# A change to a kernel

A Trainium2 kernel in raw Bass. Each change is traced through the code before it is run; then its result is given, and at the end why.

## The inputs

The reference program's inputs, by name, type and shape:

~~~text
x: float32 [3125, 32]
src: int32 [53125]
dst: int32 [53125]
edge_attr_10: float32 [53125, 10]
edge_attr_16: float32 [53125, 16]
edge_attr_3: float32 [53125, 3]
edge_weight: float32 [53125]
edge_weight1: float32 [53125, 1]
L0_gnn_W1m: float32 [80, 64]
L0_gnn_b1m: float32 [64]
L0_gnn_W2m: float32 [64, 32]
L0_gnn_b2m: float32 [32]
L0_gnn_W1u: float32 [64, 64]
L0_gnn_b1u: float32 [64]
L0_gnn_W2u: float32 [64, 32]
L0_gnn_b2u: float32 [32]
L1_gnn_Wl: float32 [3, 32, 256]
L1_gnn_bl: float32 [3, 256]
L1_gnn_Wr: float32 [3, 32, 256]
L1_gnn_br: float32 [3, 256]
L1_gnn_att: float32 [3, 8, 32]
L1_gnn_conv_bias: float32 [3, 32]
L1_gnn_bn_gamma: float32 [3, 32]
L1_gnn_bn_beta: float32 [3, 32]
L2_gnn_W1: float32 [10, 16]
L2_gnn_W2: float32 [16, 896]
L3_gnn_W1: float32 [3, 32, 32]
L3_gnn_bias1: float32 [32]
L3_gnn_gamma1: float32 [32]
L3_gnn_beta1: float32 [32]
L3_gnn_W2: float32 [3, 32, 32]
L3_gnn_bias2: float32 [32]
L3_gnn_gamma2: float32 [32]
L3_gnn_beta2: float32 [32]
~~~

## The kernel

This version passes the check below. Parts that the changes do not touch are left out, as marked.

~~~python
import concourse.bass as bass
from concourse import mybir
from concourse.alu_op_type import AluOpType as ALU
from contextlib import ExitStack
import itertools
import numpy as np
F32, I32, BF16, U8, F16 = mybir.dt.float32, mybir.dt.int32, mybir.dt.bfloat16, mybir.dt.uint8, mybir.dt.float16
ACT = mybir.ActivationFunctionType
AX = mybir.AxisListType
N, D, E = 3125, 32, 53125
PN, BN = 125, 25
R, J, W = 16, 1, 128
Q, G = 4, 4
C = -(-E // (R * W))
RW = C * W
EP = R * RW
T = R * J
FW = G * W
H = 8
DS = D + H
SR, ZD = EP + 128 * BN, 7
BIG = 1.0e30
# ... lines 23 to 27 left out
G1, G2 = 7, 4
NB = G1 * G2
def went(n, back=0):
    return n + 1 + CREDIT - back
def after(eng, sem, count):
    if count > 0:
        eng.wait_ge(sem, count)
class Mem:
    pass
class Step:
    def __init__(self, nc, name):
        self.nc, self.name, self.stack, self.semaphores = nc, name, ExitStack(), []
# ... lines 40 to 48 left out
    def sb(self, name, shape, dt=F32):
        return self.stack.enter_context(self.nc.sbuf_tensor(f"{self.name}_{name}", shape, dt))
    def ps(self, name, shape, dt=F32):
        return self.stack.enter_context(self.nc.psum_tensor(f"{self.name}_ps_{name}", shape, dt))
# ... lines 53 to 58 left out
def allocate(nc, ctx, a):
    m = Mem()
    def sb(name, shape, dt):
        return ctx.enter_context(nc.sbuf_tensor(name, shape, dt))
    m.ident = sb("ident", [128, 128], F32)
    m.keep = sb("keep", [128, G, RW], U8)
# ... lines 65 to 67 left out
    m.last = sb("last_edge", [128, BN], I32)
# ... lines 69 to 75 left out
    m.rows = sb("last_rows", [128, BN, D], F32)
    m.ones = sb("ones_over_n", [PN, PN], F32)
    m.table = nc.dram_tensor("node_table", [N, D], F32).ap()
    m.starts = nc.dram_tensor("starts_dram", [SR, DS], F32).ap()
    m.wide = nc.dram_tensor("node_wide_table", [N, DS], F32).ap()
# ... lines 81 to 84 left out
    m.grp_n = nc.dram_tensor("group_natural", [C, Q, FW], F16).ap()
    m.plc_n = nc.dram_tensor("place_natural", [C, Q, FW], BF16).ap()
    m.ew_n = nc.dram_tensor("weight_natural", [C, Q, FW], F32).ap()
    m.groups = sb("pick_groups", [PN, G1], F32)
    m.place = sb("pick_place", [128, 1], F32)
    m.stack = sb("pick_stack", [128, D], F32)
    m.a = a
    return m
def link(eng, sem, count, ins):
    count[0] += 1
    ins.then_inc(sem, 1)
    eng.wait_ge(sem, count[0])
def graph_step(nc, m):
    a = m.a
    with Step(nc, "graph") as st:
        sb = st.sb
# ... lines 101 to 131 left out
        groups = [list(range(b, min(b + 4, BN))) for b in range(0, BN, 4)]
# ... lines 133 to 174 left out
            def step(ins):
                link(dve, s["chain"], n, ins)
# ... lines 177 to 263 left out
def links_step(nc, m):
    BLOCKS = [(b, min(128, C * T - b)) for b in range(0, C * T, 128)]
    with Step(nc, "links") as st:
        sb = st.sb
        s = st.sems("chain", "ordered", "turned", "copied", "stored")
        src, hi, grp = sb("src", [128, C * T]), sb("hi", [128, C * T]), sb("grp", [128, C * T])
# ... lines 270 to 276 left out
            def step(ins):
                link(dve, s["chain"], n, ins)
# ... lines 279 to 308 left out
        def _(sp):
            for v, to in enumerate((m.ew_n, m.grp_n, m.plc_n)):
                rows = to.rearrange("c q (g w) -> (c q g) w", w=W)
# ... lines 312 to 315 left out
def norm_step(nc, m, name):
    with Step(nc, name) as st:
# ... lines 318 to 325 left out
            def step(ins):
                link(dve, s["chain"], n, ins)
# ... lines 328 to 340 left out
        @block.scalar
# ... lines 342 to 347 stand in the diff
        border = st.sb("border", [R, DS])
# ... lines 349 to 353 left out
        def _(sp):
            sp.dma_start(m.table.rearrange("(p b) f -> p (b f)", b=BN), m.h[:, :]).then_inc(s["table_stored"], 16)
# ... lines 356 to 374 left out
def collect_step(nc, m, name, sums, rows, to=None):
# ... lines 376 to 407 left out
        last = dve.tensor_tensor_scan(to[:, g, :], m.keep[:, g, c * W:(c + 1) * W], new[:, g, :], before[:, g, W - 1:W],
                                      ALU.mult, ALU.add)
# ... lines 410 to 412 left out
        eng.sem_inc(s[n], CREDIT)
# ... lines 414 to 425 stand in the diff
        xs = [sb(f"xs{k}", [128, G, W]) for k in range(2)]
        xd = [sb(f"xd{k}", [128, G, W]) for k in range(2)]
        hid = [sb(f"hid{k}", [128, 2, FW]) for k in range(2)]
        msg = [sb(f"msg{k}", [128, G, W]) for k in range(2)]
        sc = [sb(f"sc{k}", [128, G, W]) for k in range(2)]
        ob = [sb(f"ob{k}", [128, R * D]) for k in range(2)]
        w1s, w1d = sb("w1s", [128, 2, 128]), sb("w1d", [128, 2, 128])
        w1e = sb("w1e", [Q * 16, 2, 128])
# ... lines 434 to 439 stand in the diff
        ps_m = ps("m", [128, FW])
        ps_s = ps("s", [128, G, 128])
        block = st.block()
        n_w = 4 * Q + 2 + Q
        @block.sync
        def _(sp):
            def load(c):
                k = c % DEEP
                after(sp, s["dst_turned"], c - DEEP + 1)
                sp.dma_start(starts[k][:, :, :], m.starts_chunks[c]).then_inc(s[f"starts_loaded{k}"], 16)
# ... lines 450 to 455 stand in the diff
                p, rr = q // 2, q % 2
# ... lines 457 to 461 left out
            for rr in range(2):
# ... lines 463 to 473 stand in the diff
        def _(pool):
            pool.memset(w1s[:, :, :], 0.0)
# ... lines 476 to 487 stand in the diff
            for t in range(C + 2):
                if t < C:
                    act.wait_ge(s["src_turned"], t + 1)
                    after(act, s["u_made"], t - 1)
                    act.activation(xs[t % 2][:, :, :], ps_xs[:, :, :], ACT.Copy).then_inc(s["src_copied"], 1)
# ... lines 493 to 499 left out
                if 0 <= t - 2 < C:
# ... lines 501 to 505 left out
                    act.wait_ge(s["sums_turned"], c + 1)
                    after(act, s[f"sums_stored{c % 2}"], 16 * (c // 2))
# ... lines 508 to 520 stand in the diff
                for g in range(G):
                    last = pe.transpose(ps_xd[:, g, :], starts[k][:, g * Q:(g + 1) * Q, :].rearrange("p q f -> p (q f)"), m.ident[:, :])
                last.then_inc(s["dst_turned"], 1)
            def hidden(c):
                k = c % DEEP
                pe.wait_ge(s["src_copied"], c + 1)
# ... lines 527 to 539 left out
            def sums(c):
                pe.wait_ge(s["msg_scanned"], c + 1)
                after(pe, s["sums_copied"], c)
# ... lines 543 to 559 stand in the diff
            for t in range(C + 2):
# ... lines 561 to 565 left out
                if 0 <= t - 2 < C:
                    c = t - 2
                    dve.wait_ge(s["msg_ready"], c + 1)
# ... lines 569 to 574 stand in the diff
    with Step(nc, "mp_update") as st:
        sb = st.sb
        ps = st.ps
        s = st.sems("w_loaded", "joined", "transposed", "copied", "hidden_made", "hidden_ready", "out_made", "added", "bias_added")
# ... lines 579 to 587 left out
        ps_o = ps("ps_o", [PN, 2, 512])
        groups = [list(range(g, min(g + GB, BN))) for g in range(0, BN, GB)]
# ... lines 590 to 669 left out
          .then_inc(s["stat_out"], 1)
# ... lines 671 to 677 stand in the diff
    g.keep_pen = st.sb("keep_pen", [128, RW], BF16)
# ... lines 679 to 687 left out
    g.rep = st.sb("rep", [3 * Q * H, 2, Q, 128], BF16)
    g.logits = st.sb("logits", [128, RW])
    g.top = st.sb("top", [128, RW + 1])
    g.lse = st.sb("lse", [128, RW])
    g.h_t = st.sb("h_t", [D, BN, PN])
    g.rows = st.sb("rows", [128, BN, DS])
# ... lines 694 to 697 left out
def gat_prepare_step(nc, m, g):
    with Step(nc, "gat_prepare") as st:
# ... lines 700 to 714 left out
            def step(ins):
                link(dve, s["chain"], n, ins)
# ... lines 717 to 744 left out
        def _(pe):
            pe.wait_ge(s["head_ready"], 1)
            pe.transpose(ps_h[:, :], g.of_head[:, :], m.ident[:, :]).then_inc(s["head_t_made"], 1)
            pe.wait_ge(s["flags_ready"], 1)
            pe.matmul(ps_f[:, :, :], g.of_head[:, :], flags[:, :, :], start=True, stop=True).then_inc(s["flags_small"], 1)
# ... lines 750 to 765 stand in the diff
# ... lines 766 to 768 left out
        own = sb("own", [128, W])
        high = sb("high", [128, W])
        prev = sb("prev", [128, W])
# ... lines 772 to 780 stand in the diff
# ... lines 781 to 783 left out
# ... lines 784 to 800 stand in the diff
        def _(sp):
            def load(c):
                k = c % DEEP
# ... lines 804 to 817 stand in the diff
            sp.dma_start(att[:, :], a.att[layer].rearrange("h o -> (h o)").partition_broadcast(128)).then_inc(s["w_loaded"], 16)
            for half in range(2):
                sp.dma_start(attc[:, half:half + 1], a.att[layer].rearrange("(t h) o -> t (h o)", t=2)[half].unsqueeze(1),
# ... lines 821 to 825 left out
            for v, b in enumerate((a.bl[layer].rearrange("(h o) -> h o", h=H), a.br[layer].rearrange("(h o) -> h o", h=H), a.att[layer])):
# ... lines 827 to 852 stand in the diff
                act.wait_ge(s["src_turned"], c + 1)
                after(act, s[f"values_stored{c % DEEP}"], 16 * (c // DEEP))
                after(act, s["logits_made"], c - DEEP + 1)
                act.activation(xs[c % DEEP][:, :, :], ps_xs[:, :, :], ACT.Copy).then_inc(s["src_copied"], 1)
# ... lines 857 to 863 left out
            def raise_(c):
                act.wait_ge(s["args_ready"], c + 1)
                after(act, s["summed"], c - 1)
                act.activation(exps[c % 2][:, :, :], args[c % 2][:, :, :], ACT.Exp).then_inc(s["exps_made"], 1)
# ... lines 868 to 878 left out
        def _(pe):
            def take_in(c):
# ... lines 881 to 883 left out
# ... lines 884 to 912 stand in the diff
# ... lines 913 to 917 left out
                for q in range(Q):
                    pe.matmul(ps_u[q][:, :, :], wr[32 * q:32 * q + 32, 128 * half:128 * half + 128],
                              xd[c % 2][32 * q:32 * q + 32, :, :], start=False, stop=True).then_inc(s["u_made"], 1)
# ... lines 921 to 927 stand in the diff
                    pe.matmul(ps_l[32 * j:32 * j + 32, 0:W], lin_d[:, :], xd[c % 2][:, j, :], start=False, stop=False)
                for t in range(2 * Q):
                    pe.wait_ge(s["u_bent"], 2 * Q * c + t + 1)
                    for j in range(G):
# ... lines 932 to 986 stand in the diff
# ... lines 987 to 989 left out
            dve.wait_ge(s["w_loaded"], 16 * n_w)
# ... lines 991 to 1013 left out
            def soften(c):
                cs = slice(c * W, (c + 1) * W)
# ... lines 1016 to 1022 stand in the diff
                step(dve.tensor_tensor(prev[:, :], g.top[:, cs], g.keep_pen[:, cs], ALU.add))
                step(dve.tensor_tensor(prev[:, :], prev[:, :], own[:, :], ALU.max))
                after(dve, s["exps_made"], c - 1)
                dve.tensor_tensor(args[c % 2][:, 0, :], prev[:, :], g.top[:, now], ALU.subtract)
                dve.tensor_tensor(args[c % 2][:, 1, :], g.logits[:, cs], g.top[:, now], ALU.subtract).then_inc(s["args_ready"], 1)
            def add_up(c):
                cs = slice(c * W, (c + 1) * W)
                ex = exps[c % 2]
                dve.wait_ge(s["exps_made"], c + 1)
                step(dve.tensor_tensor(kept[:, :], ex[:, 0, :], g.keep[:, cs], ALU.mult))
                step(dve.tensor_tensor(begun[:, :], ex[:, 0, :], kept[:, :], ALU.subtract))
                step(dve.tensor_tensor(begun[:, :], begun[:, :], ex[:, 1, :], ALU.add))
                step(dve.tensor_tensor_scan(g.lse[:, cs], kept[:, :], begun[:, :], 0.0 if c == 0 else g.lse[:, c * W - 1:c * W],
# ... lines 1036 to 1050 stand in the diff
            add_up(C - 1)
def gat_softmax_step(nc, m, g, layer):
    with Step(nc, f"gat_softmax{layer}") as st:
        sb, ps = st.sb, st.ps
# ... lines 1055 to 1092 left out
        def _(dve):
            n = [0]
            def step(ins):
                link(dve, s["chain"], n, ins)
# ... lines 1097 to 1144 left out
            step(dve.scalar_tensor_tensor(g.lse[:, :], g.head_pen[:, :], carry[:, 1:2], g.lse[:, :], ALU.add, ALU.max))
def gat_messages_step(nc, m, g, layer):
    a = m.a
# ... lines 1148 to 1154 stand in the diff
                    "first_made", "rest_made", "second_made", "third_made", "parts_moved0", "parts_moved1", "y_made", "y_copied",
                    "spread", "spread_copied", "own_turned", "own_copied", "weighted", "weighted_pool", "heads_added", "scanned", "sums_turned", "sums_copied",
                    "sums_stored0", "sums_stored1")
        xs = [sb(f"values{k}", [128, G, W]) for k in range(DEEP)]
        parts = [sb(f"parts{k}", [128, 3, PW], BF16) for k in range(2)]
        al = [sb(f"spread{k}", [3 * Q * H, G, PW], BF16) for k in range(2)]
        y = [sb(f"y{t}", [128, FW]) for t in range(2 * Q)]
        wx = [sb(f"weighted{t}", [128, FW]) for t in range(2 * Q)]
        sc = [sb(f"sc{k}", [128, G, W]) for k in range(2)]
# ... lines 1164 to 1175 stand in the diff
            return t in (2, 6)
        def by_vector(c, t):
# ... lines 1178 to 1185 stand in the diff
                    eng.wait_ge(s["weighted_pool"], by_pool(c, t))
                else:
                    eng.wait_ge(s["weighted"], by_vector(c, t))
# ... lines 1189 to 1195 left out
        def _(sp):
# ... lines 1197 to 1200 left out
            def move(p):
                k, w = p % 2, columns(p)
                if p >= 2:
                    sp.wait_ge(s["spread"], (PIECES[p - 2][0] + PIECES[p - 2][1]) * NT)
# ... lines 1205 to 1216 left out
            for c in range(C):
# ... lines 1218 to 1220 left out
                if c >= 1:
                    sp.wait_ge(s["sums_copied"], c)
                    sp.dma_start(g.sums_chunks[c - 1], ob[(c - 1) % 2][:, :, :].rearrange("p r f -> p (r f)")).then_inc(s[f"sums_stored{(c - 1) % 2}"], 16)
                if c + DEEP < C:
                    load(c + DEEP)
            sp.wait_ge(s["sums_copied"], C)
            sp.dma_start(g.sums_chunks[C - 1], ob[(C - 1) % 2][:, :, :].rearrange("p r f -> p (r f)")).then_inc(s[f"sums_stored{(C - 1) % 2}"], 16)
# ... lines 1228 to 1230 left out
        def _(pe):
            def project(c, half):
                if half == 0:
                    pe.wait_ge(s[f"values_loaded{c % DEEP}"], 16 * (c // DEEP + 1))
                for q in range(Q):
# ... lines 1236 to 1266 stand in the diff
                for q in range(Q):
                    t = half * Q + q
                    wait_weighted(pe, c, t)
                    last = pe.matmul(ps_m[32 * q:32 * q + 32, :, :], g.mean[:, :], wx[t][:, :], start=(half == 0), stop=(half == 1))
# ... lines 1271 to 1280 stand in the diff
            for c in range(C):
# ... lines 1282 to 1299 left out
        def _(dve):
            def shifted(p):
                w = columns(p)
                dve.tensor_tensor(weights(p), weights(p), g.lse[:, PIECES[p][0] * W:PIECES[p][0] * W + w], ALU.subtract).then_inc(s["shifted"], 1)
            def rest(p):
                k, w = p % 2, columns(p)
                dve.wait_ge(s["first_made"], p + 1)
                dve.tensor_tensor(weights(p), weights(p), parts[k][:, 0, 0:w], ALU.subtract).then_inc(s["rest_made"], 1)
            def third(p):
                k, w = p % 2, columns(p)
# ... lines 1310 to 1319 stand in the diff
                after(dve, s["scanned"], c)
                scan_groups(dve, m, sc[c % 2], ps_m, sc[1 - c % 2], c).then_inc(s["scanned"], 1)
            for p in range(2):
                shifted(p)
            dve.memset(sc[1][:, :, :], 0.0).then_inc(s["state_zeroed"], 1)
# ... lines 1325 to 1343 left out
        def _(act):
            def raise_(p):
# ... lines 1346 to 1350 left out
                act.activation(parts[k][:, 0, 0:w], weights(p), ACT.Copy).then_inc(s["first_made"], 1)
            def second(p):
                k, w = p % 2, columns(p)
                act.wait_ge(s["rest_made"], p + 1)
                act.activation(parts[k][:, 1, 0:w], weights(p), ACT.Copy).then_inc(s["second_made"], 1)
            def take_y(c, t):
                act.wait_ge(s["y_made"], c * NT + t + 1)
# ... lines 1358 to 1374 stand in the diff
                second(p)
# ... lines 1376 to 1402 left out
def gat_self_step(nc, m, g, layer):
    a = m.a
    GB = 4
    groups = [list(range(b, min(b + GB, BN))) for b in range(0, BN, GB)]
    with Step(nc, f"gat_self{layer}") as st:
        sb, ps = st.sb, st.ps
# ... lines 1409 to 1416 left out
        ps_u = ps("u", [128, 4, 512])
        ps_l = ps("l", [PN, BN, H])
# ... lines 1419 to 1488 left out
def gat_norm_step(nc, m, g, layer):
    a = m.a
    with Step(nc, f"gat_norm{layer}") as st:
        sb = st.sb
        s = st.sems("w_loaded", "v_made", "v_used", "own_shifted", "own_made", *bn_sems())
# ... lines 1494 to 1497 left out
        weighted = sb("weighted", [PN, 2, 2, H * D])
# ... lines 1499 to 1513 left out
            def step(ins):
                link(dve, s["chain"], n, ins)
# ... lines 1516 to 1583 left out
        last = dve.tensor_tensor_scan(to[:, g, :], m.keep[:, g, bass.ds(c * W, W)], new[:, g, :], before[:, g, W - 1:W],
                                      ALU.mult, ALU.add)
# ... lines 1586 to 1595 left out
        last = pe.transpose(ps_s[:, j, :], sc[k][:, j, :], m.ident[:, :])
# ... lines 1597 to 1607 left out
UP = 112
# ... lines 1609 to 1623 left out
        sb, ps = st.sb, st.ps
# ... lines 1625 to 1692 left out
            def step(ins):
                link(dve, s["chain"], n, ins)
# ... lines 1695 to 1713 left out
    DEEP = 4
    with Step(nc, "equi_edges") as st:
        sb, ps = st.sb, st.ps
        s = st.sems("ids_copied", "src_rows0", "src_rows1", "starts_loaded0", "starts_loaded1", "dst_turned", "x_scanned", "pool_turn", *tail_sems(), "state_zeroed", "x_back", "a_copied", "x_left", "projected", "a_ready",
                    "a_transposed", "at_copied", "pad_zeroed", "g_made", "g_weighed", "g_halved", "g_added", "acted", "spread", "ftr_ready", "chain")
        rows = [sb(f"rows{k}", [128, R, D]) for k in range(2)]
# ... lines 1720 to 1724 left out
        at = [sb(f"inputs_t{k}", [UP, Q, 128]) for k in range(2)]
        prod = [sb(f"prod{k}", [128, K2 * OUT2]) for k in range(DEEP)]
# ... lines 1727 to 1731 left out
        sc = [sb(f"sc{k}", [128, G, W]) for k in range(2)]
        ob = [sb(f"ob{k}", [128, R * D]) for k in range(2)]
# ... lines 1734 to 1737 left out
        ps_s = ps("s", [128, G, 128])
# ... lines 1739 to 2018 left out
        sb, ps = st.sb, st.ps
# ... lines 2020 to 2023 left out
        rows = [sb(f"rows{k}", [128, R, D]) for k in range(2)]
        wrows = [sb(f"wrows{k}", [128, R, D]) for k in range(2)]
        grp = [sb(f"grp{k}", [PN, Q, FW], F16) for k in range(2)]
        plc = [sb(f"plc{k}", [128, Q, FW], BF16) for k in range(2)]
        wts = [sb(f"wts{k}", [128, FW]) for k in range(2)]
        mask = [sb(f"mask{b}", [PN, Q, FW], BF16) for b in range(G1)]
        prod = [sb(f"prod{q}", [128, FW]) for q in range(Q)]
        msg = sb("msg", [128, G, W])
        sc = [sb(f"sc{k}", [128, G, W]) for k in range(2)]
        ob = [sb(f"ob{k}", [128, R * D]) for k in range(2)]
        rest = sb("rest", [PN, BN * D])
        ps_p = ps("p", [128, Q, FW])
        ps_r = ps("r", [128, G, W])
        ps_g = ps("g", [128, G, W])
        ps_s = [ps(f"s{k}", [128, G, 128]) for k in range(2)]
# ... lines 2039 to 2084 left out
            link(dve, s["part_made"], n, dve.tensor_copy(parts[0], x))
            link(dve, s["part_made"], n, dve.tensor_tensor(rest3, x, parts[0], ALU.subtract))
            link(dve, s["part_made"], n, dve.tensor_copy(parts[1], rest3))
            dve.tensor_tensor(parts[2], rest3, parts[1], ALU.subtract).then_inc(s["table_made"], 1)
# ... lines 2089 to 2099 left out
            def select(i, q):
                if q == 0:
                    dve.wait_ge(s[f"places_loaded{i % 2}"], 16 * (i // 2 + 1))
                    after(dve, s["reduced"], i)
                dve.wait_ge(s["picked"], i * Q + q + 1)
                dve.scalar_tensor_tensor(prod[q][:, :], plc[i % 2][:, q, :], m.place[:, 0:1], ps_p[:, q, :],
                                         ALU.is_equal, ALU.mult).then_inc(s["selected"], 1)
# ... lines 2107 to 2147 left out
            def pick(i, b):
                pe.wait_ge(s["mask_made"], i * G1 + b + 1)
                for q in range(Q):
                    if b == 0:
                        after(pe, s["selected"], (i - 1) * Q + q + 1)
                    for v in range(3):
                        last = pe.matmul(ps_p[:, q, :], table[:, v, b * 128:(b + 1) * 128], mask[b][:, q, :],
                                         start=(b == 0 and v == 0), stop=(b == G1 - 1 and v == 2))
                    if b == G1 - 1:
                        last.then_inc(s["picked"], 1)
                if b < G1 - 1:
                    last.then_inc(s["mask_used"], 1)
# ... lines 2160 to 2197 left out
        sb, ps = st.sb, st.ps
        s = st.sems("w_loaded", "transposed", "copied", "mixed", *bn_sems())
# ... lines 2200 to 2206 left out
        ps_o = ps("o", [PN, 2, 512])
        groups = [list(range(t, min(t + 4, BN))) for t in range(0, BN, 4)]
# ... lines 2209 to 2235 left out
            def step(ins):
                link(dve, s["chain"], n, ins)
# ... lines 2238 to 2259 left out
        table = st.sb("pick_table", [PN, 3, NB * D], BF16)
# ... lines 2261 to 2334 left out
~~~

## The check

Each version is built for the chip and then run in the instruction-level simulator with its race detector on. The run must end, and the outputs must be finite and agree with the reference within bounds. A version can fail by a data race, a semaphore race, a deadlock, NaN or inf, wrong values, a read of memory that it has not written, or a refusal by the build. The simulator fills memory that was never written with NaN and refuses most reads of bytes that still belong to an earlier tile.

## Change 1, to the kernel above

~~~diff
--- before.py
+++ after.py
@@ -342,6 +342,7 @@
         def _(act):
             act.wait_ge(s["var_ready"], 1)
             act.activation(var[:, :], var[:, :], ACT.Sqrt).then_inc(s["std_ready"], 1)
+PERIOD = 4
 def publish_step(nc, m, name):
     with Step(nc, name) as st:
         s = st.sems("rows_ready", "table_stored", "rows_scattered", "border_rows", "border_stored")
@@ -414,12 +415,16 @@
 def mp_edges_step(nc, m):
     a = m.a
     DEEP = 3
+    gathered = [c for c in range(C) if c % PERIOD]
+    PICKS = Q * len(range(0, C, PERIOD))
+    LEAD = Q
     with Step(nc, "mp_edges") as st:
         sb, ps = st.sb, st.ps
         s = st.sems("w_zeroed", "w_loaded", "state_zeroed", *[f"src_rows{k}" for k in range(DEEP)],
                     *[f"starts_loaded{k}" for k in range(DEEP)], *[f"ef_loaded{k}" for k in range(DEEP)],
                     "src_turned", "dst_turned", "src_copied", "dst_scanned", "u_made", "hidden_ready", "msg_made", "msg_ready",
-                    "msg_scanned", "sums_turned", "sums_copied", "sums_stored0", "sums_stored1")
+                    "msg_scanned", "sums_turned", "sums_copied", "sums_stored0", "sums_stored1", "part_made", "table_made",
+                    "groups_loaded0", "groups_loaded1", "places_loaded0", "places_loaded1", "mask_made", "picked", "selected")
         rows = [sb(f"rows{k}", [128, R, D]) for k in range(DEEP)]
         starts = [sb(f"starts{k}", [128, R, D]) for k in range(DEEP)]
         ef = [sb(f"ef{k}", [Q * 16, G, W]) for k in range(DEEP)]
@@ -434,6 +439,13 @@
         w2 = sb("w2m", [128, 2, 128])
         b1 = sb("b1m", [128, 1])
         b2 = sb("b2m", [128, 1])
+        table = sb("table", [PN, 3, NB * D], BF16)
+        grp = [sb(f"grp{k}", [PN, FW], F16) for k in range(2)]
+        plc = [sb(f"plc{k}", [128, FW], BF16) for k in range(2)]
+        mask = [[sb(f"mask{k}_{b}", [PN, FW], BF16) for b in range(G1)] for k in range(2)]
+        prod = sb("prod", [128, Q, FW])
+        rest = sb("rest", [PN, BN * D])
+        ps_p = [ps(f"p{k}", [128, FW]) for k in range(2)]
         ps_xs = ps("xs", [128, G, W])
         ps_xd = ps("xd", [128, G, W])
         ps_u = ps("u", [128, 2, FW])
@@ -450,6 +462,14 @@
                 after(sp, s["u_made"], c - DEEP + 1)
                 for g in range(G):
                     sp.dma_start(ef[k][:, g, :], a.ef_t[Q * 16 * g:Q * 16 * (g + 1), c * W:(c + 1) * W]).then_inc(s[f"ef_loaded{k}"], 16)
+            def load_links(n):
+                c, q, k = PERIOD * (n // Q), n % Q, n % 2
+                after(sp, s["mask_made"], (n - 1) * G1)
+                sp.dma_start(grp[k][:, :], m.grp_n[c, q, :].partition_broadcast(PN)).then_inc(s[f"groups_loaded{k}"], 16)
+                after(sp, s["selected"], n - 1)
+                sp.dma_start(plc[k][:, :], m.plc_n[c, q, :].partition_broadcast(128)).then_inc(s[f"places_loaded{k}"], 16)
+            for n in range(2):
+                load_links(n)
             load(0)
             sp.wait_ge(s["w_zeroed"], 1)
             for q in range(Q):
@@ -463,11 +483,15 @@
                 sp.dma_start(b1[64 * rr:64 * rr + 64, :], a.b1m.unsqueeze(1), allow_slow_non_contiguous=True).then_inc(s["w_loaded"], 16)
             load(1)
             load(2)
+            for n in range(2, LEAD + 4):
+                load_links(n)
             for c in range(C):
                 sp.wait_ge(s["sums_copied"], c + 1)
                 sp.dma_start(m.sums_chunks[c], ob[c % 2][:, :]).then_inc(s[f"sums_stored{c % 2}"], 16)
                 if c + DEEP < C:
                     load(c + DEEP)
+                if c + LEAD + 4 < PICKS:
+                    load_links(c + LEAD + 4)
             for k in range(2):
                 sp.wait_ge(s[f"sums_stored{k}"], 16 * HALF)
         @block.gpsimd
@@ -476,12 +500,13 @@
             pool.memset(w1d[:, :, :], 0.0)
             pool.memset(w1e[:, :, :], 0.0)
             pool.memset(w2[:, :, :], 0.0).then_inc(s["w_zeroed"], 1)
-            for c in range(C):
-                after(pool, s["src_turned"], c - DEEP + 1)
+            for x, c in enumerate(gathered):
+                if x >= DEEP:
+                    pool.wait_ge(s["src_turned"], gathered[x - DEEP] + 1)
                 for r in range(R):
-                    pool.indirect_dma_start(rows[c % DEEP][:, r, :], None, m.table,
+                    pool.indirect_dma_start(rows[x % DEEP][:, r, :], None, m.table,
                                             bass.IndirectOffsetOnAxis(ap=m.src[:, c * T + r:c * T + r + 1], axis=0))\
-                        .then_inc(s[f"src_rows{c % DEEP}"], 16)
+                        .then_inc(s[f"src_rows{x % DEEP}"], 16)
         @block.scalar
         def _(act):
             act.wait_ge(s["w_loaded"], 16 * n_w)
@@ -508,13 +533,30 @@
                     act.activation(ob[c % 2][:, :], ps_s[:, :, :].rearrange("p g n -> p (g n)"), ACT.Copy).then_inc(s["sums_copied"], 1)
         @block.tensor
         def _(pe):
-            pe.wait_ge(s["w_loaded"], 16 * n_w)
+            def pick(n, groups):
+                for b in groups:
+                    pe.wait_ge(s["mask_made"], n * G1 + b + 1)
+                    if b == 0:
+                        after(pe, s["selected"], n - 1)
+                    for v in range(3):
+                        last = pe.matmul(ps_p[n % 2][:, :], table[:, v, b * 128:(b + 1) * 128], mask[n % 2][b][:, :],
+                                         start=(b == 0 and v == 0), stop=(b == G1 - 1 and v == 2))
+                    if b == G1 - 1:
+                        last.then_inc(s["picked"], 1)
             def take_in(c):
                 k = c % DEEP
-                pe.wait_ge(s[f"src_rows{k}"], 16 * T * (c // DEEP + 1))
-                after(pe, s["src_copied"], c)
-                for g in range(G):
-                    last = pe.transpose(ps_xs[:, g, :], rows[k][:, g * Q:(g + 1) * Q, :].rearrange("p q f -> p (q f)"), m.ident[:, :])
+                if c % PERIOD == 0:
+                    pe.wait_ge(s["selected"], Q * (c // PERIOD + 1))
+                    after(pe, s["src_copied"], c)
+                    for q in range(Q):
+                        last = pe.matmul(ps_xs[32 * q:32 * q + 32, :, :], m.stack[:, :], prod[:, q, :], start=True, stop=True)
+                else:
+                    x = gathered.index(c)
+                    pe.wait_ge(s[f"src_rows{x % DEEP}"], 16 * T * (x // DEEP + 1))
+                    after(pe, s["src_copied"], c)
+                    for g in range(G):
+                        last = pe.transpose(ps_xs[:, g, :], rows[x % DEEP][:, g * Q:(g + 1) * Q, :].rearrange("p q f -> p (q f)"),
+                                            m.ident[:, :])
                 last.then_inc(s["src_turned"], 1)
                 pe.wait_ge(s[f"starts_loaded{k}"], 16 * (c // DEEP + 1))
                 after(pe, s["dst_scanned"], c)
@@ -543,17 +585,50 @@
                 for g in range(G):
                     last = pe.transpose(ps_s[:, g, :], sc[c % 2][:, g, :], m.ident[:, :])
                 last.then_inc(s["sums_turned"], 1)
+            pe.wait_ge(s["table_made"], 1)
+            for n in range(LEAD):
+                pick(n, range(G1))
+            pe.wait_ge(s["w_loaded"], 16 * n_w)
             for t in range(C + 2):
                 if 0 <= t - 2 < C:
                     messages(t - 2)
+                if t + LEAD < PICKS:
+                    pick(t + LEAD, range(0, 4))
                 if t < C:
                     take_in(t)
                 if 0 <= t - 1 < C:
                     hidden(t - 1)
+                if t + LEAD < PICKS:
+                    pick(t + LEAD, range(4, G1))
                 if 0 <= t - 2 < C:
                     sums(t - 2)
         @block.vector
         def _(dve):
+            n = [0]
+            parts = [table[:, v, 0:BN * D] for v in range(3)]
+            def make_masks(i):
+                dve.wait_ge(s[f"groups_loaded{i % 2}"], 16 * (i // 2 + 1))
+                after(dve, s["picked"], i - 1)
+                for b in range(G1):
+                    dve.tensor_scalar(mask[i % 2][b][:, :], grp[i % 2][:, :], m.groups[:, b:b + 1], None, ALU.is_equal)\
+                       .then_inc(s["mask_made"], 1)
+            def select(i):
+                q, k = i % Q, i % 2
+                dve.wait_ge(s[f"places_loaded{k}"], 16 * (i // 2 + 1))
+                if i >= Q:
+                    dve.wait_ge(s["src_turned"], PERIOD * (i // Q - 1) + 1)
+                dve.wait_ge(s["picked"], i + 1)
+                dve.scalar_tensor_tensor(prod[:, q, :], plc[k][:, :], m.place[:, 0:1], ps_p[k][:, :],
+                                         ALU.is_equal, ALU.mult).then_inc(s["selected"], 1)
+            dve.memset(table[:, :, BN * D:], 0.0)
+            link(dve, s["part_made"], n, dve.tensor_copy(parts[0], m.h[:, :]))
+            link(dve, s["part_made"], n, dve.tensor_tensor(rest[:, :], m.h[:, :], parts[0], ALU.subtract))
+            link(dve, s["part_made"], n, dve.tensor_copy(parts[1], rest[:, :]))
+            dve.tensor_tensor(parts[2], rest[:, :], parts[1], ALU.subtract).then_inc(s["table_made"], 1)
+            make_masks(0)
+            for i in range(Q):
+                make_masks(i + 1)
+                select(i)
             dve.memset(xd[1][:, :, :], 0.0).then_inc(s["state_zeroed"], 1)
             dve.memset(sc[1][:, :, :], 0.0).then_inc(s["state_zeroed"], 1)
             dve.wait_ge(s["state_zeroed"], 2)
@@ -569,6 +644,10 @@
                     after(dve, s["sums_turned"], c - 1)
                     after(dve, s["msg_scanned"], c)
                     scan_groups(dve, m, sc[c % 2], msg[c % 2], sc[1 - c % 2], c).then_inc(s["msg_scanned"], 1)
+                if t + LEAD + 1 < PICKS:
+                    make_masks(t + LEAD + 1)
+                if t + LEAD < PICKS:
+                    select(t + LEAD)
 def mp_update_step(nc, m):
     a = m.a
     GB = 4
@@ -671,7 +750,6 @@
 def bn_act(act, s, b):
     act.wait_ge(s["bn_var"], 1)
     act.activation(b["rstd"][:, :], b["rstd"][:, :], ACT.Sqrt).then_inc(s["bn_std"], 1)
-PERIOD = 4
 def gat_memory(nc, st, m):
     g = Mem()
     g.keep = st.sb("keep", [128, RW], U8)
@@ -750,16 +828,12 @@
 def gat_scores_step(nc, m, g, layer):
     a = m.a
     DEEP = 3
-    gathered = [c for c in range(C) if c % PERIOD]
-    PICKS = Q * len(range(0, C, PERIOD))
-    LEAD = Q + 1
     with Step(nc, f"gat_scores{layer}") as st:
         sb, ps = st.sb, st.ps
         s = st.sems("w_loaded", "chain", "w_made", "lb_made", "lb_taken", "state_zeroed", *[f"src_rows{k}" for k in range(DEEP)],
                     *[f"starts_loaded{k}" for k in range(DEEP)], *[f"values_stored{k}" for k in range(DEEP)],
                     "src_turned", "dst_turned", "own_turned", "src_copied", "dst_scanned", "u_made", "u_bent", "logits_made",
-                    "logits_taken", "args_ready", "exps_made", "summed", "table_made", "groups_loaded0", "groups_loaded1", "places_loaded0",
-                    "places_loaded1", "mask_made", "mask_used", "picked", "selected")
+                    "logits_taken", "args_ready", "exps_made", "summed")
         rows = [sb(f"rows{k}", [128, R, D]) for k in range(DEEP)]
         starts = [sb(f"starts{k}", [128, R, D]) for k in range(DEEP)]
         begin = [sb(f"begin{k}", [128, R, H]) for k in range(DEEP)]
@@ -772,9 +846,10 @@
         args = [sb(f"args{k}", [128, 2, W]) for k in range(2)]
         exps = [sb(f"exps{k}", [128, 2, W]) for k in range(2)]
         kept = sb("kept", [128, W])
-        begun = high
+        begun = sb("begun", [128, W])
         wl, wr = sb("wl", [128, H * D]), sb("wr", [128, H * D])
-        att, folded = (exps[k][:, :, :].rearrange("p x w -> p (x w)") for k in range(2))
+        att = sb("att", [128, H * D])
+        folded = sb("folded", [128, H * D])
         lin_s, lin_d = sb("lin_s", [128, Q * H]), sb("lin_d", [128, Q * H])
         lin = sb("lin", [128, H])
         attc = sb("attc", [128, 2])
@@ -784,17 +859,11 @@
         bh = sb("bh", [H, 3, D])
         bh1 = sb("bh1", [H, 1])
         lb = sb("lb", [128, 1])
-        table = sb("table", [PN, 3, NB * D], BF16)
-        grp = [sb(f"grp{k}", [PN, FW], F16) for k in range(2)]
-        plc = [sb(f"plc{k}", [128, FW], BF16) for k in range(2)]
-        mask = [sb(f"mask{b}", [PN, FW], BF16) for b in range(G1)]
-        prod = sb("prod", [128, Q, FW])
-        rest = prod[0:PN, 0:2, :].rearrange("p q e -> p (q e)")[:, 0:BN * D]
         ps_u = [ps(f"u{q}", [128, G, W]) for q in range(Q)]
         ps_xs = ps("xs", [128, G, W])
         ps_xd = ps("xd", [128, G, W])
         ps_l = ps("l", [128, FW])
-        ps_p = ps("p", [128, FW])
+        ps_o = ps("own", [128, FW])
         n_w = 2 * Q + 1 + 4 + 2 + 3
         block = st.block()
         @block.sync
@@ -804,14 +873,6 @@
                 after(sp, s["own_turned"], c - DEEP + 1)
                 sp.dma_start(starts[k][:, :, :], m.starts_chunks[c]).then_inc(s[f"starts_loaded{k}"], 16)
                 sp.dma_start(begin[k][:, :, :], m.own_chunks[c]).then_inc(s[f"starts_loaded{k}"], 16)
-            def load_links(n):
-                c, q, k = PERIOD * (n // Q), n % Q, n % 2
-                after(sp, s["mask_made"], (n - 1) * G1)
-                sp.dma_start(grp[k][:, :], m.grp_n[c, q, :].partition_broadcast(PN)).then_inc(s[f"groups_loaded{k}"], 16)
-                after(sp, s["selected"], n - 1)
-                sp.dma_start(plc[k][:, :], m.plc_n[c, q, :].partition_broadcast(128)).then_inc(s[f"places_loaded{k}"], 16)
-            for n in range(2):
-                load_links(n)
             for w, to in ((a.Wl, wl), (a.Wr, wr)):
                 for q in range(Q):
                     sp.dma_start(to[32 * q:32 * q + 32, :], w[layer]).then_inc(s["w_loaded"], 16)
@@ -827,26 +888,21 @@
                 sp.dma_start(bh[:, v, :], b).then_inc(s["w_loaded"], 16)
             for c in range(DEEP):
                 load(c)
-            for n in range(2, LEAD + 1):
-                load_links(n)
             for c in range(C):
                 sp.wait_ge(s["src_copied"], c + 1)
                 sp.dma_start(g.values[c], xs[c % DEEP][:, :, :].rearrange("p g w -> p (g w)")).then_inc(s[f"values_stored{c % DEEP}"], 16)
                 if c + DEEP < C:
                     load(c + DEEP)
-                if c + LEAD + 1 < PICKS:
-                    load_links(c + LEAD + 1)
             for k in range(DEEP):
                 sp.wait_ge(s[f"values_stored{k}"], 16 * len(range(k, C, DEEP)))
         @block.gpsimd
         def _(pool):
-            for x, c in enumerate(gathered):
-                if x >= DEEP:
-                    pool.wait_ge(s["src_turned"], gathered[x - DEEP] + 1)
+            for c in range(C):
+                after(pool, s["src_turned"], c - DEEP + 1)
                 for r in range(R):
-                    pool.indirect_dma_start(rows[x % DEEP][:, r, :], None, m.table,
+                    pool.indirect_dma_start(rows[c % DEEP][:, r, :], None, m.table,
                                             bass.IndirectOffsetOnAxis(ap=m.src[:, c * T + r:c * T + r + 1], axis=0))\
-                        .then_inc(s[f"src_rows{x % DEEP}"], 16)
+                        .then_inc(s[f"src_rows{c % DEEP}"], 16)
         @block.scalar
         def _(act):
             def copy_sources(c):
@@ -884,29 +940,11 @@
                 for j in range(G):
                     last = pe.transpose(ps_xd[:, j, :], starts[k][:, j * Q:(j + 1) * Q, :].rearrange("p q f -> p (q f)"), m.ident[:, :])
                 last.then_inc(s["dst_turned"], 1)
-                if c % PERIOD == 0:
-                    pe.wait_ge(s["selected"], Q * (c // PERIOD + 1))
-                    after(pe, s["src_copied"], c)
-                    for q in range(Q):
-                        last = pe.matmul(ps_xs[32 * q:32 * q + 32, :, :], m.stack[:, :], prod[:, q, :], start=True, stop=True)
-                else:
-                    x = gathered.index(c)
-                    pe.wait_ge(s[f"src_rows{x % DEEP}"], 16 * T * (x // DEEP + 1))
-                    after(pe, s["src_copied"], c)
-                    for j in range(G):
-                        last = pe.transpose(ps_xs[:, j, :], rows[x % DEEP][:, j * Q:(j + 1) * Q, :].rearrange("p q f -> p (q f)"),
-                                            m.ident[:, :])
+                pe.wait_ge(s[f"src_rows{k}"], 16 * T * (c // DEEP + 1))
+                after(pe, s["src_copied"], c)
+                for j in range(G):
+                    last = pe.transpose(ps_xs[:, j, :], rows[k][:, j * Q:(j + 1) * Q, :].rearrange("p q f -> p (q f)"), m.ident[:, :])
                 last.then_inc(s["src_turned"], 1)
-            def pick(n, groups):
-                bank = ps_u[n][:, :, :] if n < Q else ps_p[:, :]
-                for b in groups:
-                    pe.wait_ge(s["mask_made"], n * G1 + b + 1)
-                    if b == 0 and n > Q:
-                        pe.wait_ge(s["selected"], n)
-                    for v in range(3):
-                        last = pe.matmul(bank, table[:, v, b * 128:(b + 1) * 128], mask[b][:, :],
-                                         start=(b == 0 and v == 0), stop=(b == G1 - 1 and v == 2))
-                    last.then_inc(s["picked" if b == G1 - 1 else "mask_used"], 1)
             def project(c, half):
                 if half == 0:
                     pe.wait_ge(s["src_copied"], c + 1)
@@ -921,7 +959,7 @@
             def logits(c):
                 pe.wait_ge(s["lb_taken"], 1)
                 after(pe, s["logits_taken"], c)
-                pe.transpose(ps_l[:, W:2 * W], begin[c % DEEP][:, :, :].rearrange("p r h -> p (r h)"), m.ident[:, :]).then_inc(s["own_turned"], 1)
+                pe.transpose(ps_o[:, 0:W], begin[c % DEEP][:, :, :].rearrange("p r h -> p (r h)"), m.ident[:, :]).then_inc(s["own_turned"], 1)
                 for j in range(G):
                     pe.matmul(ps_l[32 * j:32 * j + 32, 0:W], lin_s[:, :], xs[c % DEEP][:, j, :], start=True, stop=False)
                 for j in range(G):
@@ -932,55 +970,20 @@
                         last = pe.matmul(ps_l[32 * j:32 * j + 32, 0:W], wa[:, t, :], bent[t][:, j, :],
                                          start=False, stop=(t == 2 * Q - 1))
                 last.then_inc(s["logits_made"], 1)
-            pe.wait_ge(s["table_made"], 1)
-            for n in range(LEAD):
-                pick(n, range(G1))
             pe.wait_ge(s["w_made"], 1)
             pe.matmul(ps_l[:, W:W + 1], g.of_head_t[:, :], bh1[:, :], start=True, stop=True).then_inc(s["lb_made"], 1)
             take_in(0)
             for c in range(C):
                 project(c, 0)
-                if c + LEAD < PICKS:
-                    pick(c + LEAD, range(0, 4))
                 if c + 1 < C:
                     take_in(c + 1)
                 project(c, 1)
-                if c + LEAD < PICKS:
-                    pick(c + LEAD, range(4, G1))
                 logits(c)
         @block.vector
         def _(dve):
             n = [0]
             def step(ins):
                 link(dve, s["chain"], n, ins)
-            def make_masks(i):
-                dve.wait_ge(s[f"groups_loaded{i % 2}"], 16 * (i // 2 + 1))
-                for b in range(G1):
-                    if b < G1 - 1:
-                        after(dve, s["mask_used"], (i - 1) * (G1 - 1) + b + 1)
-                    else:
-                        after(dve, s["picked"], i)
-                    dve.tensor_scalar(mask[b][:, :], grp[i % 2][:, :], m.groups[:, b:b + 1], None, ALU.is_equal)\
-                       .then_inc(s["mask_made"], 1)
-            def select(i):
-                q, k = i % Q, i % 2
-                dve.wait_ge(s[f"places_loaded{k}"], 16 * (i // 2 + 1))
-                if i >= Q:
-                    dve.wait_ge(s["src_turned"], PERIOD * (i // Q - 1) + 1)
-                dve.wait_ge(s["picked"], i + 1)
-                dve.scalar_tensor_tensor(prod[:, q, :], plc[k][:, :], m.place[:, 0:1],
-                                         ps_u[q][:, :, :].rearrange("p g w -> p (g w)") if i < Q else ps_p[:, :],
-                                         ALU.is_equal, ALU.mult).then_inc(s["selected"], 1)
-            parts = [table[:, v, 0:BN * D] for v in range(3)]
-            dve.memset(table[:, :, BN * D:], 0.0)
-            step(dve.tensor_copy(parts[0], m.h[:, :]))
-            step(dve.tensor_tensor(rest[:, :], m.h[:, :], parts[0], ALU.subtract))
-            step(dve.tensor_copy(parts[1], rest[:, :]))
-            dve.tensor_tensor(parts[2], rest[:, :], parts[1], ALU.subtract).then_inc(s["table_made"], 1)
-            make_masks(0)
-            for i in range(Q):
-                make_masks(i + 1)
-                select(i)
             dve.memset(xd[1][:, :, :], 0.0).then_inc(s["state_zeroed"], 1)
             dve.memset(g.top[:, 0:1], -BIG).then_inc(s["state_zeroed"], 1)
             dve.memset(lin_s[:, :], 0.0)
@@ -1016,7 +1019,7 @@
                 now = slice(c * W + 1, (c + 1) * W + 1)
                 dve.wait_ge(s["logits_made"], c + 1)
                 dve.tensor_scalar(g.logits[:, cs], ps_l[:, 0:W], lb[:, 0:1], None, ALU.add)
-                step(dve.scalar_tensor_tensor(own[:, :], g.keep[:, cs], -BIG, ps_l[:, W:2 * W], ALU.mult, ALU.add))
+                step(dve.scalar_tensor_tensor(own[:, :], g.keep[:, cs], -BIG, ps_o[:, 0:W], ALU.mult, ALU.add))
                 dve.sem_inc(s["logits_taken"], 1)
                 step(dve.tensor_tensor(high[:, :], g.logits[:, cs], own[:, :], ALU.max))
                 step(dve.tensor_tensor_scan(g.top[:, now], g.keep_pen[:, cs], high[:, :], g.top[:, c * W:c * W + 1], ALU.add, ALU.max))
@@ -1036,15 +1039,9 @@
                                             ALU.mult, ALU.add))
                 dve.sem_inc(s["summed"], 1)
             scan_targets(0)
-            select(LEAD - 1)
-            make_masks(LEAD)
             for c in range(C):
                 if c + 1 < C:
                     scan_targets(c + 1)
-                if c + LEAD < PICKS:
-                    select(c + LEAD)
-                if c + LEAD + 1 < PICKS:
-                    make_masks(c + LEAD + 1)
                 soften(c)
                 if c >= 1:
                     add_up(c - 1)
@@ -1148,7 +1145,6 @@
     DEEP = 3
     PIECES = ((0, 2), (2, 6), (8, 6), (14, 6), (20, 6))
     PW = 6 * W
-    RING = 3
     with Step(nc, f"gat_messages{layer}") as st:
         sb, ps = st.sb, st.ps
         s = st.sems("w_loaded", "state_zeroed", *[f"values_loaded{k}" for k in range(DEEP)], "shifted", "alpha_made",
@@ -1164,12 +1160,12 @@
         ob = [sb(f"ob{k}", [128, R, DS]) for k in range(2)]
         wl = sb("wl", [128, H * D])
         ps_y = [ps(f"y{q}", [128, FW]) for q in range(Q)]
-        ps_a = [ps(f"a{k}", [128, FW]) for k in range(RING)]
+        ps_a = [ps(f"a{k}", [128, FW]) for k in range(2)]
         ps_m = ps("m", [128, G, W])
+        ps_s = ps("s", [128, G, 128])
         NT = 2 * Q
         NP = 2
         NV = NT - NP
-        ITEMS = NT + 2
         wide = [sb(f"wide{k}", [128, FW]) for k in range(NP)]
         block = st.block()
         def on_pool(t):
@@ -1178,8 +1174,6 @@
             return c * NV + t + 1 - (t >= 2) - (t >= 6)
         def by_pool(c, t):
             return c * NP + (t >= 2) + (t >= 6)
-        def slot(c, x):
-            return ps_a[(c * ITEMS + x - (c > 0)) % RING]
         def wait_weighted(eng, c, t):
             if c >= 0:
                 if on_pool(t):
@@ -1236,31 +1230,28 @@
                     after(pe, s["y_copied"], (2 * c + half - 1) * Q + q + 1)
                     pe.matmul(ps_y[q][:, :], wl[32 * q:32 * q + 32, 128 * half:128 * half + 128],
                               xs[c % DEEP][32 * q:32 * q + 32, :, :], start=True, stop=True).then_inc(s["y_made"], 1)
-            def free_slot(c, x):
-                n = c * ITEMS + x - (c > 0) - RING
-                if n < 0:
-                    return
-                c0 = (n + 1) // ITEMS
-                x0 = n - c0 * ITEMS + (c0 > 0)
-                if x0 == NT:
-                    pe.wait_ge(s["own_copied"], c0 + 1)
-                elif x0 == NT + 1:
-                    pe.wait_ge(s["sums_copied"], c0)
-                elif on_pool(x0):
-                    pe.wait_ge(s["spread_copied"], by_pool(c0, x0))
-                else:
-                    pe.wait_ge(s["weighted"], by_vector(c0, x0))
             def spread(c, t):
+                n = c * (NT + 1) + t
                 p = piece_of(c)
                 at = (c - PIECES[p][0]) * W
                 if t == 0:
                     pe.wait_ge(s[f"parts_moved{p % 2}"], 16 * 3 * G * (p // 2 + 1))
-                free_slot(c, t)
-                pe.matmul(slot(c, t)[:, :], g.rep[:, t // Q, t % Q, :], al[p % 2][:, :, at:at + W], start=True, stop=True)\
+                free_slot(n)
+                pe.matmul(ps_a[n % 2][:, :], g.rep[:, t // Q, t % Q, :], al[p % 2][:, :, at:at + W], start=True, stop=True)\
                   .then_inc(s["spread"], 1)
+            def free_slot(n):
+                if n >= 2:
+                    c, t = (n - 2) // (NT + 1), (n - 2) % (NT + 1)
+                    if t < NT and on_pool(t):
+                        pe.wait_ge(s["spread_copied"], by_pool(c, t))
+                    elif t < NT:
+                        pe.wait_ge(s["weighted"], by_vector(c, t))
+                    else:
+                        pe.wait_ge(s["own_copied"], c + 1)
             def own(c):
-                free_slot(c, NT)
-                pe.transpose(slot(c, NT)[:, 0:128], g.lse[:, c * W:(c + 1) * W], m.ident[:, :]).then_inc(s["own_turned"], 1)
+                n = c * (NT + 1) + NT
+                free_slot(n)
+                pe.transpose(ps_a[n % 2][:, 0:128], g.lse[:, c * W:(c + 1) * W], m.ident[:, :]).then_inc(s["own_turned"], 1)
             def add_heads(c, half):
                 if half == 0:
                     after(pe, s["scanned"], c)
@@ -1271,10 +1262,9 @@
                 last.then_inc(s["heads_added"], 1)
             def sums(c):
                 pe.wait_ge(s["scanned"], c + 1)
-                free_slot(c + 1, NT + 1 if c + 1 < C else 0)
-                to = slot(c + 1, NT + 1 if c + 1 < C else 0)
+                after(pe, s["sums_copied"], c)
                 for j in range(G):
-                    last = pe.transpose(to[:, j * 128:(j + 1) * 128], sc[c % 2][:, j, :], m.ident[:, :])
+                    last = pe.transpose(ps_s[:, j, :], sc[c % 2][:, j, :], m.ident[:, :])
                 last.then_inc(s["sums_turned"], 1)
             pe.wait_ge(s["w_loaded"], 16 * Q)
             project(0, 0)
@@ -1310,10 +1300,11 @@
                 dve.wait_ge(s["second_made"], p + 1)
                 dve.tensor_tensor(parts[k][:, 2, 0:w], weights(p), parts[k][:, 1, 0:w], ALU.subtract).then_inc(s["third_made"], 1)
             def weigh(c, t):
+                n = c * (NT + 1) + t
                 dve.wait_ge(s["spread"], c * NT + t + 1)
                 dve.wait_ge(s["y_copied"], c * NT + t + 1)
                 after(dve, s["heads_added"], 2 * (c - 1) + t // Q + 1)
-                dve.tensor_tensor(wx[t][:, :], slot(c, t)[:, :], y[t][:, :], ALU.mult).then_inc(s["weighted"], 1)
+                dve.tensor_tensor(wx[t][:, :], ps_a[n % 2][:, :], y[t][:, :], ALU.mult).then_inc(s["weighted"], 1)
             def scan(c):
                 dve.wait_ge(s["heads_added"], 2 * c + 2)
                 after(dve, s["sums_turned"], c - 1)
@@ -1358,17 +1349,19 @@
                 wait_weighted(act, c - 1, t)
                 act.activation(y[t][:, :], ps_y[t % Q][:, :], ACT.Copy).then_inc(s["y_copied"], 1)
             def take_spread(c, t):
+                n = c * (NT + 1) + t
                 act.wait_ge(s["spread"], c * NT + t + 1)
                 after(act, s["weighted_pool"], by_pool(c, t) - NP)
-                act.activation(wide[(t >= 6)][:, :], slot(c, t)[:, :], ACT.Copy).then_inc(s["spread_copied"], 1)
+                act.activation(wide[(t >= 6)][:, :], ps_a[n % 2][:, :], ACT.Copy).then_inc(s["spread_copied"], 1)
             def take_own(c):
+                n = c * (NT + 1) + NT
                 act.wait_ge(s["own_turned"], c + 1)
                 after(act, s[f"sums_stored{c % 2}"], 16 * (c // 2))
-                act.activation(ob[c % 2][:, :, D:DS], slot(c, NT)[:, 0:128].rearrange("p (r h) -> p r h", h=H), ACT.Copy)\
+                act.activation(ob[c % 2][:, :, D:DS], ps_a[n % 2][:, 0:128].rearrange("p (r h) -> p r h", h=H), ACT.Copy)\
                    .then_inc(s["own_copied"], 1)
             def take_sums(c):
                 act.wait_ge(s["sums_turned"], c + 1)
-                act.activation(ob[c % 2][:, :, 0:D], slot(c + 1, NT + 1 if c + 1 < C else 0)[:, :].rearrange("p (r f) -> p r f", f=D), ACT.Copy)\
+                act.activation(ob[c % 2][:, :, 0:D], ps_s[:, :, :].rearrange("p g (q f) -> p (g q) f", f=D), ACT.Copy)\
                    .then_inc(s["sums_copied"], 1)
             for p in range(2):
                 raise_(p)
~~~

### Trace

1. The hunks, in order.
 - `PERIOD = 4` moves up.
 - `mp_edges_step` gains `gathered`, `PICKS`, `LEAD`, and semaphores for the table, groups, places, masks, picks and selections.
 - It gains SBUF `table`, `grp`, `plc`, `mask`, `prod`, `rest` and two PSUM tiles `ps_p`.
 - Sync gains `load_links`. Pool skips chunks with c % 4 == 0. PE gains `pick` and a new branch in `take_in`. DVE gains `make_masks` and `select`.
 - `gat_scores_step` loses all of that and gains its own `begun`, `att`, `folded` and `ps_o`.
 - `gat_messages_step` goes from a ring of three `ps_a` to two, plus its own `ps_s`.

2. Constants. C = ceil(53125/2048) = 26, T = 16, FW = 512. Chunks 0, 4, ..., 24 make 7, so PICKS = 28 and LEAD = 4. `gathered` has 19 entries.

3. Do the banks fit? `mp_edges`: ps_p 2, xs 1, xd 1, u `[128, 2, FW]` 2, m 1, s 1, in all 8. `gat_scores`: u 4, xs, xd, l, own, in all 8. `gat_messages`: y 4, a 2, m, s, in all 8. Each exactly fills PSUM. New SBUF in `mp_edges`: table 5376, grp 2048, plc 2048, masks 14336, prod 8192, rest 3200, or 35200 bytes per partition. The step's other printed tiles come to roughly 55 KiB, so there is ample distance to the limit even with the printed persistent tiles.

4. Are the operands legal? `pick` multiplies BF16 `[125,128]` by BF16 `[125,512]` into one fp32 bank. `take_in` multiplies `m.stack` `[128,32]` by `prod` `[128,512]` into partitions 32q to 32q+31, a legal column tile, and each quadrant has its own `start=True`. The Trainium skill's PSUM page says the bits are cleared for the written quadrants only, so the four groups do not disturb each other. `select` has one PSUM tensor input. Pool touches no PSUM.

5. Who writes the new reads? `table` columns 0 to 799 come from the three parts, and 800 to 895 from the memset; b = 6 reads to 896. The three linked steps wait for part_made 1, 2, 3. `table_made` sits on the last write. `rest` is written whole before use. `m.grp_n` and `m.plc_n` are stored in `links_step`; the writers of `m.groups`, `m.place`, `m.stack` and the order of steps are in lines left out.

6. Start-up on Sync. `load_links(0)` and `(1)` have counts at or below 0. Then come load(0), weights, load(1), load(2) and links 2 to 7. Link 7 needs mask_made 42 and selected 6. DVE's prologue makes masks 0 to 4 and selects 0 to 3; its t = 0 makes mask 5 and select 4; t = 1 makes mask 6 and select 5. Do those need anything Sync issues later? Mask 6 needs link 6, which needs mask_made 35 and selected 5, met at t = 0. PE at t = 1 uses starts 1 and features 0, already issued. No cycle forms.

7. PE prologue. `pick(2)` needs mask_made 15 and selected 1. DVE does masks 0, masks 1, select 0, masks 2. `make_masks(2)` waits for picked 1 and link 2, and link 2 needs mask_made 7 and selected 1. All arrive. The moved `w_loaded` wait still precedes the first use of a weight.

8. A middle trip, t = 4. PE: messages(2), first part of pick(8), take_in(4), hidden(3), rest of pick(8), sums(2). take_in(4) waits for selected 8, which is `select(7)` at DVE t = 3. DVE at t = 4: scans, masks 9, `select(8)`. Select 8 overwrites prod slot 0 and waits for src_turned 4*(2-1)+1 = 5, posted by take_in(4) after its four matmuls. Select 8 needs picked 9, posted before PE's sums(2). sums(2) needs only the message scan, which DVE does before its masks. The ACT copy of chunk 4 comes from take_in(4), before the message work that DVE awaits. The order holds.

9. Buffer reuse. Pick n writes ps_p[n%2] after selected n-1, so select(n-2) has read it. Masks i write set i%2 after picked i-1, so pick(i-2) has finished; the skill's TensorE page states that matmuls complete in program order, so the last increment covers all seven groups. grp[k] is reloaded after masks n-2 and plc[k] after select n-2. Each load semaphore has only one load in flight, and its prior wait has passed.

10. Steady Sync. At c it issues link c+8, needing selected c+7, that is select(c+6) at DVE t = c+2. That trip uses links up to c+7, issued at trip c-1. The store of chunk c follows the same DVE trip's scan. No circular demand.

11. Last trips. Sync's last link is 27 at c = 19. Masks end at t = 22, picks and selects at t = 23. take_in(24) waits for selected 28, met by t = 23. Pool: x = 3 is c = 5 and waits src_turned 2, the use of chunk 1. take_in waits 256*(x//3+1) on the same x. Counts agree.

12. `gat_scores`. Every chunk gathers again, with ring c % 3 on both sides. `ps_o` is written after logits_taken c and read after logits_made c+1; own_turned comes earlier on the same PE queue. `begun` is no longer an alias of `high`; `att` and `folded` have 256 columns, as before. The removed selections leave no remaining wait on their semaphores in the printed lines.

13. `gat_messages`. Items are n = 9c + t, own at 9c + 8. free_slot(n) waits for n-2: for n = 4 spread_copied 1, for n = 10 own_copied 1, for n = 8 spread_copied 2. Reader and writer use the same n % 2. `ps_s` is written after sums_copied c and read after sums_turned c+1. Can the shorter ring deadlock? That rests on the PE, ACT and DVE loop order, whose lines are left out; the printed waits name the exact previous reader.

14. Values. Both branches of take_in give partition 32q+f and free (g w). Three BF16 parts of an fp32 value times a 0/1 mask keep the precision, so no value fault shows.

15. Weighing. No printed line fails. The riskiest new access is `select` overwriting `prod`, closed by the wait on `PERIOD * (i // Q - 1) + 1`. The remaining risk lies in the unseen loop around the two-slot ring and the unseen order of steps. The forecast is a pass.

Verdict before the run: it passes the check (chance of passing: 82 in 100).

### Result

The version passed the check. It also gave the right result on a Trainium2 chip.

## Why change 1 passed

A near version deadlocked:

~~~text
DeadlockException: Deadlock detected!
simulate(): machine quiescent with 5 timeline(s) still parked — deadlock:
  Core 0: SP waits for ACT, ACT waits for PE, PE waits for DVE, DVE waits for SP.
  The program has branches, so an instruction said to be still to come may never run.
  Core 0: SP is stuck at I-701 (DMACopy, kernel.py:490): mp_edges_sums_copied (Sem122) is 0 and must be >= 1. ACT I-1956 (Activation, kernel.py:533) would add 1, but comes 5 instructions after I-1948, where ACT is stuck; 25 more instructions would add to it.
[cut]
~~~

From that version to this one:

~~~diff
--- before.py
+++ after.py
@@ -484,5 +484,5 @@
             load(1)
             load(2)
-            for n in range(2, LEAD + 2):
+            for n in range(2, LEAD + 4):
                 load_links(n)
             for c in range(C):
@@ -491,6 +491,6 @@
                 if c + DEEP < C:
                     load(c + DEEP)
-                if c + LEAD + 2 < PICKS:
-                    load_links(c + LEAD + 2)
+                if c + LEAD + 4 < PICKS:
+                    load_links(c + LEAD + 4)
             for k in range(2):
                 sp.wait_ge(s[f"sums_stored{k}"], 16 * HALF)
~~~

The place most easily broken is how far Sync runs ahead of DVE. The code decides it. `make_masks(t + LEAD + 1)` makes DVE need link 6 at t = 1, one trip before its t = 2 scan of message chunk 0. PE's `sums(0)`, ACT's copy and `sums_copied` 1 all hang on that scan. So no link needed by t = 1 may stand behind `sp.wait_ge(s["sums_copied"], c + 1)`.

`for n in range(2, LEAD + 4)` issues links 2 to 7 before that wait. Link 7 itself waits for `selected` 6, which `select(5)` posts at DVE t = 1. In the loop, link c + 8 follows `sums_copied` c + 1. That count needs nothing of DVE later than the scan at t = c + 2, and link c + 8 is first used at t = c + 3.

The near version issued links 2 to 5 first, and link 6 only after `sums_copied` 1. Its message shows SP stuck with that semaphore at 0, and the ring SP, ACT, PE, DVE, SP. DVE's parked instruction is cut from the message. It is likely the first mask of `make_masks(6)`, waiting on `groups_loaded0`. The result reports a correct run of the passing version on a chip as well.

The trace in hindsight. Step 6 decided it: it asked what DVE needs from Sync at t = 1 and found link 6 issued early. Step 10 carries this on.

Step 8 is false in "sums(2) needs only the message scan": it also needs `sums_copied` 2, from `after(pe, s["sums_copied"], c)`. Step 3 is false in "roughly 55 KiB": the older printed tiles of the step come to 51208 bytes, about 50 KiB.

Step 13 left the two-slot ring open because loop lines are left out, and step 5 left open the writers of `m.groups`, `m.place` and `m.stack`. The run settles both for this version.

To carry over. When loads are issued ahead on a queue that also waits for a pipeline's finished output, find the last load a consumer needs before it can produce the first output, and check that this load stands before the first such wait.
